# A change to a kernel

A Trainium2 kernel in raw Bass. Each change is traced through the code before it is run; then its result is given, and at the end why.

## The inputs

The reference program's inputs, by name, type and shape:

~~~text
x: float32 [16, 256, 512]
ctx_1024: float32 [16, 256, 256]
mask_BxS2_bf1: bool [16, 256]
L0_xattn_Wq: float32 [512, 2048]
L0_xattn_Wk: float32 [256, 1024]
L0_xattn_Wv: float32 [256, 1024]
L0_xattn_Wo: float32 [2048, 512]
L0_ffn_gate_w: float32 [32, 512]
L0_ffn_gate_bias: float32 [32]
L0_ffn_w1: float32 [32, 512, 256]
L0_ffn_w2: float32 [32, 256, 512]
L0_ffn_w3: float32 [32, 512, 256]
L0_ffn_shared_gate: float32 [512, 512]
L0_ffn_shared_up: float32 [512, 512]
L0_ffn_shared_down: float32 [512, 512]
~~~

## The kernel

This version passes the check below. Parts that the changes do not touch are left out, as marked.

~~~python
from contextlib import ExitStack
import numpy as np
import concourse.bass as bass
import concourse.mybir as mybir
F32, F16, U32, U8 = mybir.dt.float32, mybir.dt.float16, mybir.dt.uint32, mybir.dt.uint8
ALU = mybir.AluOpType
ACT = mybir.ActivationFunctionType
AX = mybir.AxisListType
P = 128
B, T, D = 16, 256, 512
S, DC = 256, 256
HEADS, KV, HD = 16, 8, 128
PAIR = HEADS // KV
E, TOPK, GROUPS, TOPG = 32, 4, 4, 2
F, FS = 256, 512
ROUTE_SCALE = 2.0
CAP = 2 * (2 * 256 * TOPK // E)
N = B * T
EPG = E // GROUPS
TB, SB, KD, KC, FB, FSB = T // P, S // P, D // P, DC // P, F // P, FS // P
TURNS = B * KV
assert CAP == P
W_S = 64.0
X_S = 64.0
C_S = 16.0
V_S = 16.0
P_S = 1024.0
HS_S = 64.0
HE_S = 16.0
MASKED = 1e30
LN_EPS = 1e-5
SCORE_SCALE = 1.0 / float(np.sqrt(np.float32(HD)))
# ... lines 33 to 35 left out
class Queue:
    def __init__(self):
        self.steps, self.seen = [], {}
    def wait(self, *marks):
        for mark in marks:
            if mark is None:
                continue
            signal, value = mark
            if self.seen.get(id(signal), 0) < value:
                self.seen[id(signal)] = value
                self.steps.append(lambda eng, h=signal.handle, v=value: eng.wait_ge(h, v))
    def do(self, build, signal=None, by=1):
        if signal is None:
            self.steps.append(build)
            return None
        self.steps.append(lambda eng, h=signal.handle: build(eng).then_inc(h, by))
        signal.value += by
        return (signal, signal.value)
# ... lines 54 to 61 left out
def build(nc, x, ctx_t, mask, mask_cols, wq, wk, wv, wo, gate_t, gate_bias, w1, w2, w3,
          shared_gate, shared_up, shared_down, out):
    stack = ExitStack()
    with stack:
        def sbuf(name, shape, dt=F32):
            return stack.enter_context(nc.sbuf_tensor(name, [P] + list(shape), dt))
# ... lines 68 to 72 left out
        def signal(name):
            return Signal(stack.enter_context(nc.semaphore(name)))
        xn2_rows = nc.dram_tensor("xn2_rows", (N + CAP, D), F32, kind="Internal").ap()
        slot_table = nc.dram_tensor("slot_table", (CAP * E, 2), U32, kind="Internal").ap()
# ... lines 77 to 89 left out
        CHUNK = 2048
        weight_in = [sbuf(f"weight_in{n}", [CHUNK]) for n in range(2)]
        x_in = [sbuf(f"x_in{n}", [TB, D]) for n in range(2)]
        normed = sbuf("normed", [TB, D])
        xn_t = [split(f"xn_t{n}", [KD, T]) for n in range(2)]
# ... lines 95 to 110 left out
        mean_var = sbuf("mean_var", [TB, 2])
        var_eps = sbuf("var_eps", [TB])
        rstd = sbuf("rstd", [TB])
        minus_half = sbuf("minus_half", [TB])
        x1 = sbuf("x1", [TB, D])
        xn2 = sbuf("xn2", [TB, D])
        xn2_t = split("xn2_t", [KD, T])
# ... lines 118 to 123 left out
        score = sbuf("score", [TB, E])
# ... lines 125 to 133 left out
        chosen = sbuf("chosen", [TB, TOPK])
# ... lines 135 to 137 left out
        weight = sbuf("weight", [TB, TOPK])
# ... lines 139 to 144 left out
        position = sbuf("position", [TB, E])
        my_position = sbuf("my_position", [TB, TOPK])
# ... lines 147 to 150 left out
        blank = sbuf("blank", [E, 2], U32)
        EW = KD * 2 * F + FB * D
        AHEAD = 3
# ... lines 154 to 163 left out
        def bank(name):
            return stack.enter_context(nc.psum_tensor(name, [P, 512], F32))
# ... lines 166 to 170 left out
        bank_free = {}
# ... lines 172 to 178 left out
        dve_stats, pool_rstd, dve_normed = signal("dve_stats"), signal("pool_rstd"), signal("dve_normed")
        dve_residual, act_fn, dve_glu = signal("dve_residual"), signal("act_fn"), signal("dve_glu")
# ... lines 181 to 192 left out
        mark = {}
        def load(signal_, dst, src, *after):
            sync.wait(*after)
            return sync.do(lambda e: e.dma_start(dst, src), signal_, 16)
        def product(dst, a, b, first, last):
            pe.do(lambda e: e.matmul(dst, a.hi, b.hi, start=first, stop=False))
            pe.do(lambda e: e.matmul(dst, a.hi, b.lo, start=False, stop=False))
            final = lambda e: e.matmul(dst, a.lo, b.hi, start=False, stop=last)
            return final
        def products(dst, pairs, sig=None, first=True, last=True):
            for n, (a, b) in enumerate(pairs):
                final = product(dst, a, b, first and n == 0, last and n == len(pairs) - 1)
                end = n == len(pairs) - 1
                m = pe.do(final, sig if end else None)
            return m
        def split_psum(src, dst, scale, ready, vector_scale=None):
            s = scale if vector_scale is None else vector_scale
            act.wait(ready)
            hi = act.do(lambda e: e.activation(dst.hi, src, ACT.Copy, scale=s), act_hi)
            dve.wait(hi)
            return dve.do(lambda e: e.scalar_tensor_tensor(dst.lo, src, s, dst.hi, ALU.mult, ALU.subtract), dve_lo)
        def split_sbuf(src, dst, scale, ready, free=None):
            pool.wait(ready, free)
            hi = pool.do(lambda e: e.tensor_scalar(dst.hi, src, scale, 1.0, ALU.mult, ALU.mult), pool_hi)
            dve.wait(ready, free, hi)
            return dve.do(lambda e: e.scalar_tensor_tensor(dst.lo, src, scale, dst.hi, ALU.mult, ALU.subtract), dve_lo)
        def constants():
            pool.do(lambda e: e.memset(ident[:, :], 0.0), consts)
            pool.do(lambda e: e.memset(earlier[:, :], 1.0), consts)
            pool.do(lambda e: e.memset(lower[:, :, :], 1.0), consts)
            pool.do(lambda e: e.memset(xn2[:, 0, :], 0.0), consts)
            pool.do(lambda e: e.memset(blank[:, :, 1], 0), consts)
            m = pool.do(lambda e: e.memset(minus_half[:, :], -0.5), consts)
            pool.wait(m)
# ... lines 227 to 234 left out
            pool.do(lambda e: e.iota(expert_no[:, :], pattern=[[1, E]], base=0, channel_multiplier=0,
                                     allow_small_or_imprecise_dtypes=True), consts)
            m = pool.do(lambda e: e.iota(blank[:, :, 0], pattern=[[0, E]], base=N, channel_multiplier=1), consts)
            mark["consts"] = m
            for q in (pool, dve, pe, act):
# ... lines 240 to 248 left out
        def blank_rows():
            load(out_blank, slot_table.rearrange("(p e) c -> p (e c)", e=E), blank[:, :, :].rearrange("p e c -> p (e c)"),
                 mark["consts"])
            load(out_blank, xn2_rows[N:N + CAP, :], xn2[:, 0, :])
            load(out_blank, out[N:N + CAP, :], xn2[:, 0, :])
            mark["blank"] = (out_blank, out_blank.value)
        weight_jobs = []
        def weight_job(name, dst, src, rows, cols):
            weight_jobs.append((name, dst, src, rows, cols))
        def rows_of(w):
            return w.rearrange("(k p) n -> p k n", p=P)
        def plan_weights():
            weight_job("wk", wk_s, rows_of(wk), KC, KV * HD)
            weight_job(("wq", 0), wq_s[:, :, 0:512], rows_of(wq)[:, :, 0:512], KD, 512)
            weight_job("wv", wv_s, rows_of(wv), KC, KV * HD)
            for c in range(4):
                if c:
                    weight_job(("wq", c), wq_s[:, :, c * 512:(c + 1) * 512], rows_of(wq)[:, :, c * 512:(c + 1) * 512], KD, 512)
                weight_job(("wo", c), wo_s[:, 4 * c:4 * c + 4, :], rows_of(wo)[:, 4 * c:4 * c + 4, :], 4, D)
            weight_job("gate", gate_s, rows_of(gate_t), KD, E)
            weight_job("sg", sg_s, rows_of(shared_gate), KD, FS)
            weight_job("su", su_s, rows_of(shared_up), KD, FS)
            weight_job("sd", sd_s, rows_of(shared_down), FSB, D)
        loaded, prepared = [0], [0]
        def load_weight():
            if loaded[0] == len(weight_jobs):
                return
            n = loaded[0]
            name, dst, src, rows, cols = weight_jobs[n]
            buf = weight_in[n % 2][:, 0:rows * cols].rearrange("p (k n) -> p k n", k=rows)
            mark["in", name] = load(in_weight[n % 2], buf, src, mark.get(("weight_free", n % 2)))
            loaded[0] += 1
        def prepare_weight():
            if prepared[0] == len(weight_jobs):
                return
            n = prepared[0]
            name, dst, src, rows, cols = weight_jobs[n]
            buf = weight_in[n % 2][:, 0:rows * cols].rearrange("p (k n) -> p k n", k=rows)
            mark[name] = mark["weight_free", n % 2] = split_sbuf(buf, dst, W_S, mark["in", name])
            prepared[0] += 1
            load_weight()
        def load_x(b):
            mark["x", b] = load(in_x[b % 2], x_in[b % 2][:, :, :],
                                x[b * T:(b + 1) * T, :].rearrange("(t p) d -> p t d", p=P), mark.get(("x1", b - 2)))
        def load_ctx(b):
            mark["ctx_in", b] = load(in_ctx, ctx_in[:, :, :], ctx_t[:, b * S:(b + 1) * S].rearrange("(k p) s -> p k s", p=P),
                                     mark.get(("ctx", b - 1)))
        def prepare_ctx(b):
            mark["ctx", b] = split_sbuf(ctx_in[:, :, :], ctx_s[b % 2], C_S, mark["ctx_in", b],
                                        mark.get(("key_pe", (b - 1) * KV - 1)))
        def load_mask(b):
            mark["mask_in", b] = load(in_mask, mask_in[:, :], mask[b:b + 1, :].broadcast_to([P, S]),
                                      mark.get(("mask", b - 1)))
        def prepare_mask(b):
            pool.wait(mark["mask_in", b], mark.get(("max", (b - 1) * KV - 1)))
            mark["mask", b] = pool.do(lambda e: e.tensor_scalar(mask_add[b % 2][:, :], mask_in[:, :], -1.0, MASKED,
                                                                ALU.add, ALU.mult), pool_mask)
        def layer_norm(src, dst, ready, free):
            dve.wait(ready, mark.get("rstd"))
            for t in range(TB):
                m = dve.do(lambda e, t=t: e.bn_stats(stats[:, t, :], src[:, t, :]), dve_stats)
            dve.wait(m)
            for t in range(TB):
                m = dve.do(lambda e, t=t: e.bn_aggr(mean_var[:, t, :], stats[:, t, :]), dve_stats)
            pool.wait(m, mark.get("normed_last"))
            m = pool.do(lambda e: e.tensor_scalar(var_eps[:, :], mean_var[:, :, 1], LN_EPS, 1.0, ALU.add, ALU.mult), pool_rstd)
            pool.wait(m)
            m = mark["rstd"] = pool.do(lambda e: e.tensor_tensor(rstd[:, :], var_eps[:, :], minus_half[:, :], ALU.pow), pool_rstd)
            def apply():
                dve.wait(m, *free)
                for t in range(TB):
                    r = dve.do(lambda e, t=t: e.tensor_scalar(dst[:, t, :], src[:, t, :], mean_var[:, t, 0:1], rstd[:, t:t + 1],
                                                              ALU.subtract, ALU.mult), dve_normed)
                mark["normed_last"] = r
                return r
            return apply
        def transpose_rows(src, dst, t, ready, free, scale):
            dstb = ps_fill[1]
            pe.wait(ready, bank_free.get("fill1"))
            for k in range(KD):
                m = pe.do(lambda e, k=k: e.transpose(dstb[:, k * P:(k + 1) * P], src[:, t, k * P:(k + 1) * P], ident[:, :]),
                          pe_fill if k == KD - 1 else None)
            act.wait(*free)
            r = split_psum(dstb[:, :].rearrange("p (k t) -> p k t", k=KD), dst[:, :, t * P:(t + 1) * P], scale, m)
            bank_free["fill1"] = r
            return r
        def query(i, h):
            b, g = divmod(i, KV)
            pe.wait(mark["xn_t", b], mark["wq", g // 2], bank_free.get("query"))
            n = (g * PAIR + h) * HD
            m = products(ps_query[:, h * T:(h + 1) * T],
                         [(wq_s[:, k, n:n + HD], xn_t[b % 2][:, k, :]) for k in range(KD)],
                         pe_query if h == PAIR - 1 else None)
            if h < PAIR - 1:
                return
            act.wait(mark.get(("score_pe", i - 1)))
            mark["query_pe", i] = m
            mark["query", i] = bank_free["query"] = split_psum(ps_query[:, :], q_t, 1.0 / (W_S * X_S), m)
        def key(i):
            b, g = divmod(i, KV)
            pe.wait(mark["ctx", b], mark["wk"], bank_free.get("fill0"))
            m = products(ps_fill[0][:, 0:S], [(wk_s[:, k, g * HD:(g + 1) * HD], ctx_s[b % 2][:, k, :]) for k in range(KC)], pe_key)
            mark["key_pe", i] = m
            act.wait(mark.get(("score_pe", i - 1)))
            mark["key", i] = bank_free["fill0"] = split_psum(ps_fill[0][:, 0:S], k_t, 1.0 / (W_S * C_S), m)
        def value(b, half, s):
            cols = slice(half * 512, (half + 1) * 512)
            pe.wait(mark["ctx", b], mark["wv"], bank_free.get("fill1"))
            m = products(ps_fill[1][:, :], [(ctx_s[b % 2][:, k, s * P:(s + 1) * P], wv_s[:, k, cols]) for k in range(KC)], pe_fill)
            act.wait(mark.get(("head_pe", (b - 1) * KV - 1)))
            n = b * SB + s
            mark["value", b, half, s] = bank_free["fill1"] = split_psum(
                ps_fill[1][:, :], v_s[b % 2][:, s, cols], None, m, vector_scale=value_scale[:, n:n + 1])
        def scores(i):
            pe.wait(mark["query", i], mark["key", i], bank_free.get("score"))
            for h in range(PAIR):
                for t in range(TB):
                    c = h * T + t * P
                    m = products(ps_score[h][:, t * S:(t + 1) * S], [(q_t[:, c:c + P], k_t)],
                                 pe_score if t == TB - 1 else None)
                mark["score_pe", i, h] = m
            mark["score_pe", i] = m
        def softmax_exp(i):
            b = i // KV
            dve.wait(mark["mask", b], mark.get(("trans_pe", i - 1)))
            for c in range(PAIR * TB):
                h, t = divmod(c, TB)
                dve.wait(mark["score_pe", i, h])
                m = dve.do(lambda e, c=c, h=h, t=t: e.tensor_tensor_reduce(
                    out=probs[:, c, :], in0=ps_score[h][:, t * S:(t + 1) * S], in1=mask_add[b % 2][:, :],
                    scale=-SCORE_SCALE, scalar=3e38, op0=ALU.add, op1=ALU.min, accum_out=neg_max[:, c:c + 1]), dve_max)
                act.wait(m)
                a = act.do(lambda e, c=c: e.activation(probs[:, c, :], probs[:, c, :], ACT.Exp, bias=neg_max[:, c:c + 1],
                                                       scale=-1.0, accum_out=prob_sum[:, c:c + 1]), act_exp)
            mark["max", i] = bank_free["score"] = m
            mark["exp", i] = a
        def softmax_norm(i):
            dve.wait(mark["exp", i], mark.get(("norm", i - 1)))
            r = dve.do(lambda e: e.reciprocal(prob_inv[:, :], prob_sum[:, :]), dve_inv)
            pool.wait(r)
            for c in range(PAIR * TB):
                m = pool.do(lambda e, c=c: e.tensor_scalar(probs[:, c, :], probs[:, c, :], prob_inv[:, c:c + 1], P_S,
                                                           ALU.mult, ALU.mult), pool_norm)
            mark["norm", i] = m
        def transpose_probs(i):
            pe.wait(mark["norm", i], bank_free.get("fill0"), bank_free.get("fill1"))
            ms = []
            for s in range(SB):
                for c in range(PAIR * TB):
                    m = pe.do(lambda e, s=s, c=c: e.transpose(ps_fill[s][:, c * P:(c + 1) * P], probs[:, c, s * P:(s + 1) * P],
                                                              ident[:, :]), pe_trans if c == PAIR * TB - 1 else None)
                ms.append(m)
            mark["trans_pe", i] = ms[-1]
            act.wait(mark.get(("head_pe", i - 1)))
            for s in range(SB):
                mark["probs", i] = bank_free[f"fill{s}"] = split_psum(ps_fill[s][:, :], p_t[:, s, :], 1.0, ms[s])
        def attend(i):
            b, g = divmod(i, KV)
            pe.wait(mark["probs", i], mark["value", b, g // 4, 0], mark["value", b, g // 4, 1], bank_free.get("head"))
            m = products(ps_head[:, :], [(v_s[b % 2][:, s, g * HD:(g + 1) * HD], p_t[:, s, :]) for s in range(SB)], pe_head)
            mark["head_pe", i] = m
            act.wait(mark.get(("out_pe", i - 1)))
            mark["head", i] = bank_free["head"] = split_psum(ps_head[:, :], o_t, 1.0 / P_S, m)
        def project(i):
            b, g = divmod(i, KV)
            pe.wait(mark["head", i], mark["wo", g // 2], bank_free.get("out") if g == 0 else None)
            for t in range(TB):
                m = products(ps_out[t][:, :], [(o_t[:, h * T + t * P:h * T + (t + 1) * P], wo_s[:, g * PAIR + h, :])
                                               for h in range(PAIR)],
                             pe_out if t == TB - 1 else None, first=g == 0, last=g == KV - 1)
            mark["out_pe", i] = m
        def residual(b):
            dve.wait(mark["out_pe", b * KV + KV - 1], mark["x", b], mark.get(("rows_out", b - 1)))
            for t in range(TB):
                m = dve.do(lambda e, t=t: e.scalar_tensor_tensor(x1[:, t, :], ps_out[t][:, :], 1.0 / (V_S * W_S),
                                                                 x_in[b % 2][:, t, :], ALU.mult, ALU.add), dve_residual)
            mark["x1", b] = bank_free["out"] = m
        def gate(b):
            pe.wait(mark["xn2_t", b], mark["gate"], bank_free.get("fill1"))
            for t in range(TB):
                m = products(ps_fill[1][:, t * E:(t + 1) * E],
                             [(xn2_t[:, k, t * P:(t + 1) * P], gate_s[:, k, :]) for k in range(KD)],
                             pe_fill if t == TB - 1 else None)
            act.wait(m)
            m = act.do(lambda e: e.activation(exp_neg[:, :, :], ps_fill[1][:, 0:TB * E].rearrange("p (t e) -> p t e", e=E),
                                              ACT.Exp, scale=-1.0 / (W_S * X_S)), act_fn)
            bank_free["fill1"] = mark["exp_neg", b] = m
        def chain(build_):
            m = dve.do(build_, dve_route)
            dve.wait(m)
            return m
        def choose(b):
            dve.wait(mark["exp_neg", b])
            chain(lambda e: e.tensor_scalar(exp_neg[:, :, :], exp_neg[:, :, :], 1.0, None, ALU.add))
            chain(lambda e: e.reciprocal(score[:, :, :], exp_neg[:, :, :]))
            mark["score_read", b] = chain(lambda e: e.tensor_tensor(
                biased[:, :, :], score[:, :, :], bias_row[:, :].unsqueeze(1).broadcast_to([P, TB, E]), ALU.add))
            flat = biased[:, :, :].rearrange("p t e -> p (t e)")
            for g in range(TB * GROUPS):
                m = dve.do(lambda e, g=g: e.max(group_top[:, g, :], flat[:, g * EPG:(g + 1) * EPG]), dve_route)
            dve.wait(m)
            top = group_top[:, :, :].rearrange("p (t g) k -> p t g k", t=TB)
            chain(lambda e: e.tensor_tensor(group_score[:, :, :], top[:, :, :, 0], top[:, :, :, 1], ALU.add))
            full = [P, TB, GROUPS, GROUPS]
            mine = group_score[:, :, :].unsqueeze(3).broadcast_to(full)
            other = group_score[:, :, :].unsqueeze(2).broadcast_to(full)
            dve.do(lambda e: e.tensor_tensor(beats[:, :, :, :], other, mine, ALU.is_gt))
            chain(lambda e: e.tensor_tensor(ties[:, :, :, :], other, mine, ALU.is_equal))
            chain(lambda e: e.tensor_tensor(ties[:, :, :, :], ties[:, :, :, :],
                                            lower[:, :, :].unsqueeze(1).broadcast_to(full), ALU.mult))
            chain(lambda e: e.tensor_tensor(beats[:, :, :, :], beats[:, :, :, :], ties[:, :, :, :], ALU.add))
            chain(lambda e: e.reduce_sum(group_rank[:, :, :], beats[:, :, :, :], AX.X))
            chain(lambda e: e.tensor_scalar(group_rank[:, :, :], group_rank[:, :, :], float(TOPG), None, ALU.is_lt))
            by_group = biased[:, :, :].rearrange("p t (g e) -> p (t g) e", g=GROUPS)
            chain(lambda e: e.tensor_tensor(by_group, by_group, group_rank[:, :, :].rearrange("p t g -> p (t g)")
                                            .unsqueeze(2).broadcast_to([P, TB * GROUPS, EPG]), ALU.mult))
            for t in range(TB):
                m = dve.do(lambda e, t=t: e.max(top8[:, t, :], biased[:, t, :]), dve_route)
            dve.wait(m)
            for t in range(TB):
                m = dve.do(lambda e, t=t: e.max_index(top8_at[:, t, :], top8[:, t, :], biased[:, t, :]), dve_route)
            dve.wait(m)
            chain(lambda e: e.tensor_copy(chosen[:, :, :], top8_at[:, :, 0:TOPK]))
            for t in range(TB):
                m = dve.do(lambda e, t=t: e.tensor_tensor(
                    one_hot[:, t, :, :], expert_no[:, :].unsqueeze(1).broadcast_to([P, TOPK, E]),
                    chosen[:, t, :].unsqueeze(2).broadcast_to([P, TOPK, E]), ALU.is_equal), dve_route)
            dve.wait(m, mark.get(("rank_pe", b - 1)))
            def count_uses(e):
                with nc.allow_low_precision(reason="0 and 1 are exact in float16"):
                    return e.reduce_sum(uses[:, :, :], one_hot[:, :, :, :].rearrange("p t k e -> p t e k"), AX.X)
            mark["uses", b] = dve.do(count_uses, dve_route)
            pick(score, weight)
            chain(lambda e: e.reduce_sum(weight_sum[:, :], weight[:, :, :], AX.X))
            chain(lambda e: e.tensor_scalar(weight_sum[:, :], weight_sum[:, :], 1e-20, None, ALU.add))
            chain(lambda e: e.reciprocal(weight_inv[:, :], weight_sum[:, :]))
            chain(lambda e: e.tensor_scalar(weight_inv[:, :], weight_inv[:, :], ROUTE_SCALE, None, ALU.mult))
            dve.wait(mark.get(("scattered", b - 2)))
            mark["weight", b] = dve.do(lambda e: e.tensor_tensor(
                entry[b % 2][:, :, :, 1].bitcast(F32), weight[:, :, :], weight_inv[:, :].unsqueeze(2).broadcast_to([P, TB, TOPK]),
                ALU.mult), dve_route)
        def pick(table_, dst):
            for t in range(TB):
                m = dve.do(lambda e, t=t: e.tensor_tensor(
                    picked[:, t, :, :], one_hot[:, t, :, :], table_[:, t, :].unsqueeze(1).broadcast_to([P, TOPK, E]), ALU.mult),
                    dve_route)
            dve.wait(m)
            chain(lambda e: e.reduce_sum(dst[:, :, :], picked[:, :, :, :], AX.X))
        def rank(b):
            ps = ps_fill[1]
            pe.wait(mark["uses", b], bank_free.get("fill1"))
            for t in range(TB):
                for u in range(t + 1):
                    pe.do(lambda e, t=t, u=u: e.matmul(ps[:, t * E:(t + 1) * E], (earlier if u == t else ones)[:, :],
                                                       uses[:, u, :], start=u == 0, stop=u == t))
            for u in range(TB):
                m = pe.do(lambda e, u=u: e.matmul(ps[:, TB * E:(TB + 1) * E], ones[:, :], uses[:, u, :], start=u == 0,
                                                  stop=u == TB - 1), pe_fill if u == TB - 1 else None)
            mark["rank_pe", b] = m
        def place(b):
            ps = ps_fill[1]
            dve.wait(mark["rank_pe", b])
            chain(lambda e: e.tensor_tensor(position[:, :, :], ps[:, 0:TB * E].rearrange("p (t e) -> p t e", e=E),
                                            taken[:, :].unsqueeze(1).broadcast_to([P, TB, E]), ALU.add))
            bank_free["fill1"] = chain(lambda e: e.tensor_tensor(taken[:, :], ps[:, TB * E:(TB + 1) * E], taken[:, :], ALU.add))
            pick(position, my_position)
            chain(lambda e: e.scalar_tensor_tensor(slot_f[:, :, :], my_position[:, :, :], float(E), chosen[:, :, :],
                                                   ALU.mult, ALU.add))
            mark["slot", b] = dve.do(lambda e: e.tensor_copy(slot_at[b % 2][:, :, :], slot_f[:, :, :]), dve_route)
        def record(b):
            pool.wait(mark.get(("scattered", b - 2)))
            pool.do(lambda e: e.iota(entry[b % 2][:, :, :, 0], pattern=[[P, TB], [0, TOPK]], base=b * T, channel_multiplier=1),
                    pool_entry)
            pool.wait((pool_entry, pool_entry.value), mark["weight", b], mark["slot", b], mark["blank"])
            for t in range(TB):
                for k in range(TOPK):
                    m = pool.do(lambda e, t=t, k=k: e.indirect_dma_start(
                        slot_table, bass.IndirectOffsetOnAxis(ap=slot_at[b % 2][:, t, k:k + 1], axis=0),
                        entry[b % 2][:, t, k, :], None, bounds_check=CAP * E - 1, oob_is_err=False), scattered[b % 2], 16)
            mark["scattered", b] = m
        def swiglu(g_psum, u_psum, dst, scale, ready, free):
            k = 1.0 / (W_S * X_S)
            act.wait(ready, mark.get("glu_last"))
            m = act.do(lambda e: e.activation(tanh_g[:, :], g_psum, ACT.Tanh, scale=0.5 * k), act_fn)
            dve.wait(m)
            m = dve.do(lambda e: e.scalar_tensor_tensor(gated[:, :], tanh_g[:, :], 1.0, g_psum, ALU.add, ALU.mult), dve_glu)
            dve.wait(m, *free)
            m = dve.do(lambda e: e.scalar_tensor_tensor(dst, gated[:, :], 0.5 * k * k * scale, u_psum, ALU.mult, ALU.mult), dve_glu)
            mark["glu_last"] = m
            return m
        def shared_up_part(b, f):
            pe.wait(mark["xn2_t", b], mark["sg"], mark["su"], bank_free.get("fill1"))
            for n, w in enumerate((sg_s, su_s)):
                m = products(ps_fill[1][:, n * T:(n + 1) * T], [(w[:, k, f * P:(f + 1) * P], xn2_t[:, k, :]) for k in range(KD)],
                             pe_fill if n else None)
            mark["xn2_t_read", b] = m
            m = swiglu(ps_fill[1][:, 0:T], ps_fill[1][:, T:2 * T], hidden[:, :], HS_S, m, [mark.get("hidden_read")])
            bank_free["fill1"] = m
            pool.wait(m, mark.get(("shared_pe", b - 1)))
            m = pool.do(lambda e: e.tensor_scalar(h_t.hi[:, f, :], hidden[:, :], 1.0, 1.0, ALU.mult, ALU.mult), pool_hi)
            pool.wait(m)
            mark["hidden", b] = mark["hidden_read"] = pool.do(
                lambda e: e.tensor_tensor(h_t.lo[:, f, :], hidden[:, :], h_t.hi[:, f, :], ALU.subtract), pool_hi)
        def shared_down_part(b, t):
            pe.wait(mark["hidden", b], mark["sd"], bank_free.get("fill1"))
            m = products(ps_fill[1][:, :], [(h_t[:, f, t * P:(t + 1) * P], sd_s[:, f, :]) for f in range(FSB)], pe_fill)
            mark["shared_pe", b] = m
            dve.wait(m, mark["x1", b])
            m = bank_free["fill1"] = dve.do(lambda e: e.scalar_tensor_tensor(
                x1[:, t, :], ps_fill[1][:, :], 1.0 / (HS_S * W_S), x1[:, t, :], ALU.mult, ALU.add), dve_residual)
            r = b * T + t * P
            mark["rows_out", b] = load(out_rows, out[r:r + P, :], x1[:, t, :], m)
        norms = {}
        def before_x(b):
            norms["x"] = layer_norm(x_in[b % 2], normed, mark["x", b], [mark.get(("xn_t", b - 1))])
        def apply_x(b):
            mark["normed", b] = norms["x"]()
        def x_t(b, t):
            mark["xn_t", b] = transpose_rows(normed, xn_t[b % 2], t, mark["normed", b],
                                             [mark.get(("query_pe", (b - 1) * KV - 1))], X_S)
        def before_xn2(b):
            norms["x1"] = layer_norm(x1, xn2, mark["x1", b],
                                     [mark.get(("xn2_out", b - 1)), mark.get(("xn2_t", b - 1)), mark["blank"]])
        def apply_xn2(b):
            m = mark["xn2", b] = norms["x1"]()
            mark["xn2_out", b] = load(out_xn2, xn2_rows[b * T:(b + 1) * T, :].rearrange("(t p) d -> p t d", p=P),
                                      xn2[:, :, :], m)
        def xn2_transposed(b, t):
            mark["xn2_t", b] = transpose_rows(xn2, xn2_t, t, mark["xn2", b], [mark.get(("xn2_t_read", b - 1))], X_S)
        def fillers(b, j):
            ahead, behind = b + 1 < B, 0 <= b - 1
            a, z = b + 1, b - 1
            none = lambda: None
            table_ = {
                0: [ahead and (lambda: value(a, 0, 0)), ahead and (lambda: value(a, 0, 1))],
                1: [ahead and (lambda: value(a, 1, 0)), ahead and (lambda: value(a, 1, 1))],
                2: [behind and (lambda: xn2_transposed(z, 0)), behind and (lambda: xn2_transposed(z, 1))],
                3: [behind and (lambda: gate(z)), behind and (lambda: shared_up_part(z, 0))],
                4: [ahead and (lambda: x_t(a, 0)), behind and (lambda: shared_up_part(z, 1))],
                5: [ahead and (lambda: x_t(a, 1)), behind and (lambda: shared_up_part(z, 2))],
                6: [behind and (lambda: (rank(z), place(z))), behind and (lambda: shared_up_part(z, 3))],
                7: [behind and (lambda: shared_down_part(z, 0)), behind and (lambda: shared_down_part(z, 1))],
            }
            return [f or none for f in table_[j]]
        def side_work(b, j):
            ahead, behind = b + 1 < B, 0 <= b - 1
            if j == 1:
                if behind:
                    before_xn2(b - 1)
                    apply_xn2(b - 1)
                if ahead:
                    load_x(b + 1)
                    load_mask(b + 1)
            if j == 2 and ahead:
                prepare_mask(b + 1)
                before_x(b + 1)
            if j == 3:
                if ahead:
                    apply_x(b + 1)
                if behind:
                    choose(b - 1)
            if j == 4 and b + 2 < B:
                load_ctx(b + 2)
            if j == 7:
                if behind:
                    record(b - 1)
                if b + 2 < B:
                    prepare_ctx(b + 2)
        def prologue():
            plan_weights()
            load_ctx(0)
# ... lines 620 to 624 left out
            blank_rows()
            prepare_ctx(0)
            load_ctx(1)
            prepare_weight()
            before_x(0)
            apply_x(0)
            for t in range(TB):
                x_t(0, t)
            key(0)
            prepare_weight()
            for h in range(PAIR):
                query(0, h)
            prepare_mask(0)
            prepare_ctx(1)
        prepare_at = {0: 2, 2: 2, 4: 2, 6: 2, 7: 1, 8: 1, 9: 1}
        def attention():
            for i in range(TURNS + 1):
                b, j = divmod(i, KV)
                if i < TURNS:
                    scores(i)
                    softmax_exp(i)
                if i == 0:
                    prepare_weight()
                if i == 0:
                    for half in range(2):
                        for s in range(SB):
                            value(0, half, s)
                if i + 1 < TURNS:
                    query(i + 1, 0)
                if i:
                    attend(i - 1)
                if i < TURNS:
                    softmax_norm(i)
                first, second = fillers(b, j) if i < TURNS else (lambda: None,) * 2
                first()
                if i + 1 < TURNS:
                    query(i + 1, 1)
                    key(i + 1)
                second()
                if i:
                    project(i - 1)
                for _ in range(prepare_at.get(i, 0)):
                    prepare_weight()
                if i < TURNS:
                    side_work(b, j)
                    transpose_probs(i)
                if i and j == 0:
                    residual(b - 1)
        def expert_views(n):
            w = expert_in[n % AHEAD]
            up = w[:, 0:KD * 2 * F].rearrange("p (k n) -> p k n", k=KD)
            down = w[:, KD * 2 * F:].rearrange("p (k n) -> p k n", k=FB)
            return up, down
        def load_expert(e_):
            up, down = expert_views(e_)
            after = [mark.get(("expert_split", e_ - AHEAD)), mark["query_pe", TURNS - 1], mark["key_pe", TURNS - 1]]
            sig = in_expert[e_ % AHEAD]
            load(sig, up[:, :, 0:F], w1[e_].rearrange("(p k) n -> p k n", p=P), *after)
            load(sig, up[:, :, F:2 * F], w3[e_].rearrange("(p k) n -> p k n", p=P))
            mark["expert_in", e_] = load(sig, down, w2[e_].rearrange("(p k) n -> p k n", p=P))
        def prepare_expert(e_, part):
            src, dst = expert_in[e_ % AHEAD], expert_w[e_ % AHEAD]
            third = EW // 3
            at = slice(part * third, (part + 1) * third)
            free = [mark.get(("expert_y_pe", e_ - AHEAD)), mark["out_pe", TURNS - 1]]
            if part < 2:
                act.wait(mark["expert_in", e_], *free)
                m = act.do(lambda e: e.activation(dst.hi[:, at], src[:, at], ACT.Copy, scale=W_S), act_hi)
            else:
                pool.wait(mark["expert_in", e_], *free)
                m = pool.do(lambda e: e.tensor_scalar(dst.hi[:, at], src[:, at], W_S, 1.0, ALU.mult, ALU.mult), pool_hi)
            dve.wait(mark["expert_in", e_], m, *free)
            mark["expert_split", e_] = dve.do(lambda e: e.scalar_tensor_tensor(
                dst.lo[:, at], src[:, at], W_S, dst.hi[:, at], ALU.mult, ALU.subtract), dve_lo)
        def load_table():
            m = load(in_table, table[:, :, :].rearrange("p e c -> p (e c)"), slot_table.rearrange("(p e) c -> p (e c)", e=E),
                     mark["scattered", B - 1], mark["scattered", B - 2])
            dve.wait(m)
            pool.wait(m)
            mark["slot_weight"] = dve.do(lambda e: e.tensor_scalar(slot_weight[:, :], table[:, :, 1].bitcast(F32),
                                                                   1.0 / (HE_S * W_S), None, ALU.mult), dve_route)
            act.wait(mark["slot_weight"])
        def gather(e_):
            pool.wait(mark.get(("rows_pe", e_ - 3)), mark["xn2_out", B - 1], mark["x1", B - 1], mark["x1", B - 2])
            mark["gathered", e_] = pool.do(lambda e: e.indirect_dma_start(
                rows_in[e_ % 3], None, xn2_rows, bass.IndirectOffsetOnAxis(ap=table[:, e_, 0:1], axis=0),
                bounds_check=N + CAP - 1, oob_is_err=True), gathered[e_ % 3], 16)
        def expert_rows(e_):
# ... lines 713 to 718 left out
            mark["rows_pe", e_] = m
            act.wait(mark.get(("expert_up_pe", e_ - 2)), mark["query_pe", TURNS - 1])
            mark["rows_t", e_] = bank_free[f"fill{e_ % 2}"] = split_psum(
                ps[:, :].rearrange("p (k c) -> p k c", k=KD), rows_t[e_ % 2][:, :, 0:P], X_S, m)
        def expert_up(e_):
            ps = ps_score[e_ % 2]
            w = expert_w[e_ % AHEAD][:, 0:KD * 2 * F]
            pe.wait(mark["rows_t", e_], mark["expert_split", e_], bank_free.get(f"up{e_ % 2}"), bank_free.get("score"))
            m = products(ps[:, :], [(rows_t[e_ % 2][:, k, 0:P], w[:, k * 2 * F:(k + 1) * 2 * F]) for k in range(KD)], pe_score)
            mark["expert_up_pe", e_] = m
# ... lines 729 to 754 left out
        def tail():
            z = B - 1
            for e_ in range(AHEAD):
                load_expert(e_)
            before_xn2(z)
            apply_xn2(z)
            for t in range(TB):
                xn2_transposed(z, t)
            gate(z)
            choose(z)
            shared_up_part(z, 0)
            rank(z)
            place(z)
            record(z)
            load_table()
            for e_ in range(3):
                gather(e_)
# ... lines 772 to 779 left out
        def experts():
# ... lines 781 to 800 left out
            pool.wait(mark["added", E - 1])
            sync.wait(mark["rows_out", B - 1], mark["xn2_out", B - 1], mark["blank"])
        prologue()
        attention()
# ... lines 805 to 812 left out
def kernel(x, ctx_1024, mask_BxS2_bf1, L0_xattn_Wq, L0_xattn_Wk, L0_xattn_Wv, L0_xattn_Wo, L0_ffn_gate_w, L0_ffn_gate_bias,
# ... lines 814 to 830 left out
    args = [nc.dram_tensor(k, a.shape, mybir.dt.from_np(a.dtype), kind="ExternalInput").ap() for k, a in arrays.items()]
    out = nc.dram_tensor("out_rows_dram", (N + CAP, D), F32, kind="ExternalOutput").ap()
# ... lines 833 to 836 left out
~~~

## The check

Each version is built for the chip and then run in the instruction-level simulator with its race detector on. The run must end, and the outputs must be finite and agree with the reference within bounds. A version can fail by a data race, a semaphore race, a deadlock, NaN or inf, wrong values, a read of memory that it has not written, or a refusal by the build. The simulator fills memory that was never written with NaN and refuses most reads of bytes that still belong to an earlier tile.

## Change 1, to the kernel above

~~~diff
--- before.py
+++ after.py
@@ -1,3 +1,4 @@
+from collections import deque
 from contextlib import ExitStack
 import numpy as np
 import concourse.bass as bass
@@ -216,6 +217,18 @@
             hi = pool.do(lambda e: e.tensor_scalar(dst.hi, src, scale, 1.0, ALU.mult, ALU.mult), pool_hi)
             dve.wait(ready, free, hi)
             return dve.do(lambda e: e.scalar_tensor_tensor(dst.lo, src, scale, dst.hi, ALU.mult, ALU.subtract), dve_lo)
+        side = deque()
+        def begin(name, pieces):
+            side.append((name, pieces))
+        def piece():
+            if side and next(side[0][1], "end") == "end":
+                side.popleft()
+                piece()
+        def finish(name):
+            while any(n == name for n, _ in side):
+                _, pieces = side.popleft()
+                for _ in pieces:
+                    pass
         def constants():
             pool.do(lambda e: e.memset(ident[:, :], 0.0), consts)
             pool.do(lambda e: e.memset(earlier[:, :], 1.0), consts)
@@ -279,14 +292,16 @@
             mark["in", name] = load(in_weight[n % 2], buf, src, mark.get(("weight_free", n % 2)))
             loaded[0] += 1
         def prepare_weight():
-            if prepared[0] == len(weight_jobs):
-                return
             n = prepared[0]
             name, dst, src, rows, cols = weight_jobs[n]
             buf = weight_in[n % 2][:, 0:rows * cols].rearrange("p (k n) -> p k n", k=rows)
-            mark[name] = mark["weight_free", n % 2] = split_sbuf(buf, dst, W_S, mark["in", name])
             prepared[0] += 1
+            for k in range(rows):
+                mark[name] = mark["weight_free", n % 2] = split_sbuf(buf[:, k], dst[:, k], W_S, mark["in", name])
+                if k < rows - 1:
+                    yield
             load_weight()
+            yield
         def load_x(b):
             mark["x", b] = load(in_x[b % 2], x_in[b % 2][:, :, :],
                                 x[b * T:(b + 1) * T, :].rearrange("(t p) d -> p t d", p=P), mark.get(("x1", b - 2)))
@@ -307,6 +322,8 @@
             dve.wait(ready, mark.get("rstd"))
             for t in range(TB):
                 m = dve.do(lambda e, t=t: e.bn_stats(stats[:, t, :], src[:, t, :]), dve_stats)
+                if t < TB - 1:
+                    yield
             dve.wait(m)
             for t in range(TB):
                 m = dve.do(lambda e, t=t: e.bn_aggr(mean_var[:, t, :], stats[:, t, :]), dve_stats)
@@ -314,14 +331,12 @@
             m = pool.do(lambda e: e.tensor_scalar(var_eps[:, :], mean_var[:, :, 1], LN_EPS, 1.0, ALU.add, ALU.mult), pool_rstd)
             pool.wait(m)
             m = mark["rstd"] = pool.do(lambda e: e.tensor_tensor(rstd[:, :], var_eps[:, :], minus_half[:, :], ALU.pow), pool_rstd)
-            def apply():
-                dve.wait(m, *free)
-                for t in range(TB):
-                    r = dve.do(lambda e, t=t: e.tensor_scalar(dst[:, t, :], src[:, t, :], mean_var[:, t, 0:1], rstd[:, t:t + 1],
-                                                              ALU.subtract, ALU.mult), dve_normed)
-                mark["normed_last"] = r
-                return r
-            return apply
+            yield
+            yield
+            dve.wait(m, *free)
+            for t in range(TB):
+                mark["normed_last"] = dve.do(lambda e, t=t: e.tensor_scalar(
+                    dst[:, t, :], src[:, t, :], mean_var[:, t, 0:1], rstd[:, t:t + 1], ALU.subtract, ALU.mult), dve_normed)
         def transpose_rows(src, dst, t, ready, free, scale):
             dstb = ps_fill[1]
             pe.wait(ready, bank_free.get("fill1"))
@@ -422,7 +437,8 @@
             for t in range(TB):
                 m = dve.do(lambda e, t=t: e.scalar_tensor_tensor(x1[:, t, :], ps_out[t][:, :], 1.0 / (V_S * W_S),
                                                                  x_in[b % 2][:, t, :], ALU.mult, ALU.add), dve_residual)
-            mark["x1", b] = bank_free["out"] = m
+                mark["x1", b] = bank_free["out"] = m
+                yield
         def gate(b):
             pe.wait(mark["xn2_t", b], mark["gate"], bank_free.get("fill1"))
             for t in range(TB):
@@ -443,12 +459,15 @@
             chain(lambda e: e.reciprocal(score[:, :, :], exp_neg[:, :, :]))
             mark["score_read", b] = chain(lambda e: e.tensor_tensor(
                 biased[:, :, :], score[:, :, :], bias_row[:, :].unsqueeze(1).broadcast_to([P, TB, E]), ALU.add))
+            yield
             flat = biased[:, :, :].rearrange("p t e -> p (t e)")
             for g in range(TB * GROUPS):
                 m = dve.do(lambda e, g=g: e.max(group_top[:, g, :], flat[:, g * EPG:(g + 1) * EPG]), dve_route)
             dve.wait(m)
+            yield
             top = group_top[:, :, :].rearrange("p (t g) k -> p t g k", t=TB)
             chain(lambda e: e.tensor_tensor(group_score[:, :, :], top[:, :, :, 0], top[:, :, :, 1], ALU.add))
+            yield
             full = [P, TB, GROUPS, GROUPS]
             mine = group_score[:, :, :].unsqueeze(3).broadcast_to(full)
             other = group_score[:, :, :].unsqueeze(2).broadcast_to(full)
@@ -457,42 +476,52 @@
             chain(lambda e: e.tensor_tensor(ties[:, :, :, :], ties[:, :, :, :],
                                             lower[:, :, :].unsqueeze(1).broadcast_to(full), ALU.mult))
             chain(lambda e: e.tensor_tensor(beats[:, :, :, :], beats[:, :, :, :], ties[:, :, :, :], ALU.add))
+            yield
             chain(lambda e: e.reduce_sum(group_rank[:, :, :], beats[:, :, :, :], AX.X))
             chain(lambda e: e.tensor_scalar(group_rank[:, :, :], group_rank[:, :, :], float(TOPG), None, ALU.is_lt))
+            yield
             by_group = biased[:, :, :].rearrange("p t (g e) -> p (t g) e", g=GROUPS)
             chain(lambda e: e.tensor_tensor(by_group, by_group, group_rank[:, :, :].rearrange("p t g -> p (t g)")
                                             .unsqueeze(2).broadcast_to([P, TB * GROUPS, EPG]), ALU.mult))
             for t in range(TB):
                 m = dve.do(lambda e, t=t: e.max(top8[:, t, :], biased[:, t, :]), dve_route)
             dve.wait(m)
+            yield
             for t in range(TB):
                 m = dve.do(lambda e, t=t: e.max_index(top8_at[:, t, :], top8[:, t, :], biased[:, t, :]), dve_route)
             dve.wait(m)
+            yield
             chain(lambda e: e.tensor_copy(chosen[:, :, :], top8_at[:, :, 0:TOPK]))
             for t in range(TB):
                 m = dve.do(lambda e, t=t: e.tensor_tensor(
                     one_hot[:, t, :, :], expert_no[:, :].unsqueeze(1).broadcast_to([P, TOPK, E]),
                     chosen[:, t, :].unsqueeze(2).broadcast_to([P, TOPK, E]), ALU.is_equal), dve_route)
+            yield
             dve.wait(m, mark.get(("rank_pe", b - 1)))
             def count_uses(e):
                 with nc.allow_low_precision(reason="0 and 1 are exact in float16"):
                     return e.reduce_sum(uses[:, :, :], one_hot[:, :, :, :].rearrange("p t k e -> p t e k"), AX.X)
             mark["uses", b] = dve.do(count_uses, dve_route)
-            pick(score, weight)
+            yield
+            yield from pick(score, weight)
+            yield
             chain(lambda e: e.reduce_sum(weight_sum[:, :], weight[:, :, :], AX.X))
             chain(lambda e: e.tensor_scalar(weight_sum[:, :], weight_sum[:, :], 1e-20, None, ALU.add))
             chain(lambda e: e.reciprocal(weight_inv[:, :], weight_sum[:, :]))
             chain(lambda e: e.tensor_scalar(weight_inv[:, :], weight_inv[:, :], ROUTE_SCALE, None, ALU.mult))
+            yield
             dve.wait(mark.get(("scattered", b - 2)))
             mark["weight", b] = dve.do(lambda e: e.tensor_tensor(
                 entry[b % 2][:, :, :, 1].bitcast(F32), weight[:, :, :], weight_inv[:, :].unsqueeze(2).broadcast_to([P, TB, TOPK]),
                 ALU.mult), dve_route)
+            yield
         def pick(table_, dst):
             for t in range(TB):
                 m = dve.do(lambda e, t=t: e.tensor_tensor(
                     picked[:, t, :, :], one_hot[:, t, :, :], table_[:, t, :].unsqueeze(1).broadcast_to([P, TOPK, E]), ALU.mult),
                     dve_route)
             dve.wait(m)
+            yield
             chain(lambda e: e.reduce_sum(dst[:, :, :], picked[:, :, :, :], AX.X))
         def rank(b):
             ps = ps_fill[1]
@@ -511,10 +540,12 @@
             chain(lambda e: e.tensor_tensor(position[:, :, :], ps[:, 0:TB * E].rearrange("p (t e) -> p t e", e=E),
                                             taken[:, :].unsqueeze(1).broadcast_to([P, TB, E]), ALU.add))
             bank_free["fill1"] = chain(lambda e: e.tensor_tensor(taken[:, :], ps[:, TB * E:(TB + 1) * E], taken[:, :], ALU.add))
-            pick(position, my_position)
+        def find_slots(b):
+            yield from pick(position, my_position)
             chain(lambda e: e.scalar_tensor_tensor(slot_f[:, :, :], my_position[:, :, :], float(E), chosen[:, :, :],
                                                    ALU.mult, ALU.add))
             mark["slot", b] = dve.do(lambda e: e.tensor_copy(slot_at[b % 2][:, :, :], slot_f[:, :, :]), dve_route)
+            yield
         def record(b):
             pool.wait(mark.get(("scattered", b - 2)))
             pool.do(lambda e: e.iota(entry[b % 2][:, :, :, 0], pattern=[[P, TB], [0, TOPK]], base=b * T, channel_multiplier=1),
@@ -558,21 +589,20 @@
                 x1[:, t, :], ps_fill[1][:, :], 1.0 / (HS_S * W_S), x1[:, t, :], ALU.mult, ALU.add), dve_residual)
             r = b * T + t * P
             mark["rows_out", b] = load(out_rows, out[r:r + P, :], x1[:, t, :], m)
-        norms = {}
-        def before_x(b):
-            norms["x"] = layer_norm(x_in[b % 2], normed, mark["x", b], [mark.get(("xn_t", b - 1))])
-        def apply_x(b):
-            mark["normed", b] = norms["x"]()
+        def normalise_x(b):
+            yield from layer_norm(x_in[b % 2], normed, mark["x", b], [mark.get(("xn_t", b - 1))])
+            mark["normed", b] = mark["normed_last"]
+            yield
         def x_t(b, t):
             mark["xn_t", b] = transpose_rows(normed, xn_t[b % 2], t, mark["normed", b],
                                              [mark.get(("query_pe", (b - 1) * KV - 1))], X_S)
-        def before_xn2(b):
-            norms["x1"] = layer_norm(x1, xn2, mark["x1", b],
-                                     [mark.get(("xn2_out", b - 1)), mark.get(("xn2_t", b - 1)), mark["blank"]])
-        def apply_xn2(b):
-            m = mark["xn2", b] = norms["x1"]()
+        def normalise_x1(b):
+            yield from layer_norm(x1, xn2, mark["x1", b],
+                                  [mark.get(("xn2_out", b - 1)), mark.get(("xn2_t", b - 1)), mark["blank"]])
+            m = mark["xn2", b] = mark["normed_last"]
             mark["xn2_out", b] = load(out_xn2, xn2_rows[b * T:(b + 1) * T, :].rearrange("(t p) d -> p t d", p=P),
                                       xn2[:, :, :], m)
+            yield
         def xn2_transposed(b, t):
             mark["xn2_t", b] = transpose_rows(xn2, xn2_t, t, mark["xn2", b], [mark.get(("xn2_t_read", b - 1))], X_S)
         def fillers(b, j):
@@ -590,30 +620,20 @@
                 7: [behind and (lambda: shared_down_part(z, 0)), behind and (lambda: shared_down_part(z, 1))],
             }
             return [f or none for f in table_[j]]
-        def side_work(b, j):
+        def begin_side_work(b, j):
             ahead, behind = b + 1 < B, 0 <= b - 1
             if j == 1:
                 if behind:
-                    before_xn2(b - 1)
-                    apply_xn2(b - 1)
+                    begin("x1 normed", normalise_x1(b - 1))
                 if ahead:
                     load_x(b + 1)
                     load_mask(b + 1)
             if j == 2 and ahead:
                 prepare_mask(b + 1)
-                before_x(b + 1)
-            if j == 3:
-                if ahead:
-                    apply_x(b + 1)
-                if behind:
-                    choose(b - 1)
+                begin("x normed", normalise_x(b + 1))
             if j == 4 and b + 2 < B:
                 load_ctx(b + 2)
-            if j == 7:
-                if behind:
-                    record(b - 1)
-                if b + 2 < B:
-                    prepare_ctx(b + 2)
+        before_fillers = {2: "x1 normed", 4: "x normed", 6: "chosen", 1: "residual"}
         def prologue():
             plan_weights()
             load_ctx(0)
@@ -625,13 +645,14 @@
             blank_rows()
             prepare_ctx(0)
             load_ctx(1)
-            prepare_weight()
-            before_x(0)
-            apply_x(0)
+            begin("wk", prepare_weight())
+            begin("x", normalise_x(0))
+            finish("x")
             for t in range(TB):
                 x_t(0, t)
             key(0)
-            prepare_weight()
+            begin("wq", prepare_weight())
+            finish("wq")
             for h in range(PAIR):
                 query(0, h)
             prepare_mask(0)
@@ -640,36 +661,57 @@
         def attention():
             for i in range(TURNS + 1):
                 b, j = divmod(i, KV)
+                for _ in range(prepare_at.get(i, 0) + (i == 0)):
+                    begin("weight", prepare_weight())
+                    if i == 0 and "wv" not in mark:
+                        finish("weight")
                 if i < TURNS:
+                    begin_side_work(b, j)
                     scores(i)
                     softmax_exp(i)
-                if i == 0:
-                    prepare_weight()
                 if i == 0:
                     for half in range(2):
                         for s in range(SB):
                             value(0, half, s)
                 if i + 1 < TURNS:
                     query(i + 1, 0)
+                piece()
                 if i:
                     attend(i - 1)
                 if i < TURNS:
                     softmax_norm(i)
+                if j in before_fillers:
+                    finish(before_fillers[j])
                 first, second = fillers(b, j) if i < TURNS else (lambda: None,) * 2
                 first()
+                if i < TURNS and b and j == 3:
+                    begin("chosen", choose(b - 1))
+                if i < TURNS and b and j == 6:
+                    begin("slots", find_slots(b - 1))
+                piece()
                 if i + 1 < TURNS:
                     query(i + 1, 1)
+                    piece()
                     key(i + 1)
+                piece()
                 second()
+                piece()
                 if i:
                     project(i - 1)
-                for _ in range(prepare_at.get(i, 0)):
-                    prepare_weight()
+                piece()
+                if i < TURNS and j == 7:
+                    if b:
+                        finish("slots")
+                        record(b - 1)
+                    if b + 2 < B:
+                        prepare_ctx(b + 2)
+                if prepare_at.get(i, 0):
+                    finish("weight")
                 if i < TURNS:
-                    side_work(b, j)
                     transpose_probs(i)
                 if i and j == 0:
-                    residual(b - 1)
+                    begin("residual", residual(b - 1))
+                piece()
         def expert_views(n):
             w = expert_in[n % AHEAD]
             up = w[:, 0:KD * 2 * F].rearrange("p (k n) -> p k n", k=KD)
@@ -756,15 +798,19 @@
             z = B - 1
             for e_ in range(AHEAD):
                 load_expert(e_)
-            before_xn2(z)
-            apply_xn2(z)
+            finish("residual")
+            begin("x1 normed", normalise_x1(z))
+            finish("x1 normed")
             for t in range(TB):
                 xn2_transposed(z, t)
             gate(z)
-            choose(z)
+            begin("chosen", choose(z))
+            finish("chosen")
             shared_up_part(z, 0)
             rank(z)
             place(z)
+            begin("slots", find_slots(z))
+            finish("slots")
             record(z)
             load_table()
             for e_ in range(3):
~~~

### Trace

1. The hunks in order:
   - The import of `deque`.
   - A FIFO `side` with `begin`, `piece` and `finish`, acting at build time only.
   - `prepare_weight` becomes a generator splitting per row `k` (`weight_in`, weight splits, `pool_hi`, `dve_lo`) and loses its early return.
   - `layer_norm` becomes a generator (`stats`, `mean_var`, `var_eps`, `rstd`, `normed` or `xn2`).
   - `residual` sets `mark["x1", b]` and `bank_free["out"]` inside its `t` loop and yields (`x1`, `x_in`, `ps_out`).
   - `choose` and `pick` yield between routing operations, and `place` hands its tail to `find_slots`.
   - `normalise_x` and `normalise_x1` replace the before/apply pairs.
   - `begin_side_work` moves ahead of `scores(i)` and still issues `load_x` and `load_mask` at j = 1. The work of j = 7 moves into `attention`.
   - Prologue, `attention` and `tail` call the generators through the deque.

2. Deque mechanics. `next(side[0][1], "end") == "end"` is false for a yielded `None`. An exhausted generator is popped and the next one gets its piece. `finish(name)` drains from the head until no entry of that name remains. Only the head ever advances, so generators run strictly in the order they were begun. Two layer norms therefore cannot interleave in `stats` or `mean_var`.

3. Can a queue deadlock? Every `wait` uses a mark whose `do` was already appended. The build order is thus one valid serial order across all queues, and no cycle exists in the printed lines.

4. Weight jobs: wk, wq0, wv, wo0, wq1, wo1, wq2, wo2, wq3, wo3, gate, sg, su, sd make 14.
   - Calls: 2 in the prologue, 3 at i = 0, 2 each at i = 2, 4 and 6, and 1 each at 7, 8 and 9, which is 14. The lost early return is never needed.
   - At i = 0 the first begin is wv, finished at once because `"wv" not in mark`. The next two stay queued until `finish("weight")`.
   - Could `mark["wq", 1]` be used half set? `query(2, 0)` is built at i = 1, after `finish("weight")` of i = 0. wq2 (ready at i = 2, used at i = 3) and wq3 (4, used at 5) also hold. wo3 is ready at i = 6 and used by `project(6)` at i = 7.
   - `load_weight()` runs only after the last row, so the buffer's free mark is the last `dve_lo`, and each DVE split waited for its pool `hi`. This closes.

5. Residual, with b = 1 as the first trip that has something behind it. At i = 8 (b = 1, j = 0) the su job is finished by `finish("weight")`, leaving the deque empty. After `transpose_probs(8)` come `begin("residual", residual(0))` and `piece()`. That piece appends the DVE waits, then the operation for t = 0, which reads `x_in[0][:, 0, :]`. It sets `mark["x1", 0]` to that operation's `dve_residual` value, 1 (no earlier printed increment), and yields. The operation for t = 1 is not yet in the DVE queue.

6. Question: who uses `mark["x1", 0]` before t = 1 is appended? At i = 9 (j = 1) the loop begins the sd weight and calls `begin_side_work(1, 1)`. That calls `load_x(2)`, which writes `x_in[2 % 2][:, :, :]`, all of `x_in[0]`, after `mark.get(("x1", b - 2))`, which is `("x1", 0)`. The value found is `(dve_residual, 1)`, the t = 0 operation only. The whole buffer, row block t = 1 included, is then overwritten by a DMA from the sync queue.

7. When is t = 1 appended? After `load_x(2)` the builder appends `scores(9)`, the four max operations of `softmax_exp(9)`, each behind `mark["score_pe", 9, h]`, and `query(10, 0)`. The first `piece()` then appends the t = 1 operation, which reads `x_in[0][:, 1, :]` and makes `dve_residual` 2. `finish("residual")` follows too late: the DMA's wait value is already fixed at 1.

8. Is there another ordering? For the read to precede the DMA, sync would have to wait for t = 1 or something after it. Sync entries before `load_x(2)` were built earlier and can name only earlier increments. For the DMA to precede the read, DVE would have to wait on `mark["x", 2]`; the residual waited on `mark["x", 0]` once, at its start. `mark["x", 2]` is first waited for by `normalise_x(2)`, begun at j = 2. The two accesses are unordered both ways, and the DMA can run while DVE is still held by the scores. The old code built all of `residual(b - 1)` before the next step, so its mark covered both reads.

9. The same occurs at later trips. At b = 2, `residual(1)` has had its t = 0 piece at j = 0, and `load_x(3)` writes `x_in[1]` behind that mark alone. At b = 14, `load_x(15)` does so again. At b = 15, `ahead` is false and no load follows. At b = 0, `load_x(1)` finds no mark and needs none, since `x_in[1]` has no earlier reader.

10. Other users of the partial marks. `bank_free["out"]` is read by `project` with g = 0 at j = 1, after `finish("residual")`. `normalise_x1` starts behind the residual in the FIFO, and its argument `mark["x1", b]` is looked up on its first `next`, so it gets the final value. `tail` calls `finish("residual")` before it begins. These close.

11. Layer norm. `xn2_transposed` at j = 2 follows `finish("x1 normed")`, and `x_t` at j = 4 follows `finish("x normed")`. The rstd wait keeps bn_stats behind the pool reads, and `pool.wait(m, mark.get("normed_last"))` keeps `rstd` until the previous apply is done. These close.

12. Routing. `choose` is begun at j = 3 after `gate(z)` has set `mark["exp_neg", z]`, and is finished before `rank` at j = 6. `find_slots` is begun after `place` and finished before `record` at j = 7. `picked`, `one_hot` and `chosen` keep one user at a time. `mark["weight", b]` exists before `record`. No operand or dtype changes beyond per-row slices of SBUF tensors, so engine legality is unaffected. The definition behind `dst[:, k]` is left out, but passing lines already index these splits.

13. Finding. The reload of `x_in[b % 2]` waits for only the first half of the residual's reads, because the mark is published after t = 0 while the load is built between the pieces. It does not depend on timing: no happens-before edge exists on any schedule, first at i = 9. The Trainium skill says engines are unsynchronised except through semaphores, and that unsynced concurrent access to the same memory is a real hazard. Wrong values could follow from the same overlap, but the race detector meets the unordered pair first. The forecast is a data race on `x_in`.

Verdict before the run: it fails with a data race (chance of passing: 3 in 100).

### Result

The version failed with a data race.

~~~text
RaceCondition: Single-core race (core 0)
WRITE(x_in0) without proper synchronization with prior op READ(x_in0) which is DVE instruction #215, but this WRITE is only synchronized with DVE instructions through #206. The current op is SDMA packets on HWDGE queue of SP (qSPDynamicHW) engines 0,1,2,3,4,5,6,7,8,9,10,11,12,13,14,15 (#26 on engine 0).
Prior Instruction I-6316 : DVE TensorScalarPtr out=[dt.float32@x1_set+512:[[1024, 128], [1, 512]]] in=[dt.float32@ps_out1_set:[[512, 128], [1, 512]], 0.0009765625, dt.float32@x_in0_set+512:[[1024, 128], [1, 512]]] op0=AluOpType.mult reverse0=False op1=AluOpType.add reverse1=False apply_transpose=False is_tensor_scalar_addr=False is_scalar_tensor_tensor=True is_tensor_tensor_scan=False negate_second_output=False  update:S[dve_residual]++1
Current Instruction I-94 :  SP DMACopy wait:S[dve_residual]>=1 out=[dt.float32@x_in0_set:[[1024, 128], [512, 2], [1, 512]]] in=[dt.float32@x_set+262144:[[512, 128], [65536, 2], [1, 512]]] queue=qSPDynamicHW mode=Copy oob_is_err=True cce_op=AluOpType.bypass single_packet=False ant_dge_precooked=True  update:S[in_x0]+=16
~~~

## Trying a fix

Steps 6 to 8 already found this fault. The message's DMA, I-94, writes all of `x_in0` after `dve_residual>=1`, while I-6316, the t = 1 read, only then adds its increment. The load has to be built after `finish("residual")`; moving only `load_x` there keeps the residual in pieces.

~~~diff
--- before.py
+++ after.py
@@ -627,5 +627,4 @@
                     begin("x1 normed", normalise_x1(b - 1))
                 if ahead:
-                    load_x(b + 1)
                     load_mask(b + 1)
             if j == 2 and ahead:
@@ -683,4 +682,6 @@
                 if j in before_fillers:
                     finish(before_fillers[j])
+                if j == 1 and b + 1 < B:
+                    load_x(b + 1)
                 first, second = fillers(b, j) if i < TURNS else (lambda: None,) * 2
                 first()
~~~

At j = 1 `finish("residual")` has now built both reads, so `mark["x1", b - 1]` carries the second increment when `load_x(b + 1)` looks it up. `normalise_x(b + 1)` is begun at j = 2 and still finds `mark["x", b + 1]`. The sync queue keeps a valid build order, so no deadlock is expected, and no memory is added. Other partial marks are consumed after a finish or, like the weight buffer's free mark in step 4, only after the last row. The remaining risk is a later race that this stop hid, likely around left-out lines. Chance of passing: 88 in 100.

The patched version passed the check.

The pass confirms that moving `load_x(b + 1)` closes the race; nothing more was hidden from this check. It was not run on a chip. The patch cures the fault: the load now waits for both reads. The t = 1 read is built behind the four max operations of `softmax_exp(i)`, so the load can no longer run alongside those. "The load has to be built after `finish("residual")`" is too strong: the `piece()` after `query(i + 1, 0)` already builds t = 1.

## Why change 1 failed

The rule that decides is in the Trainium skill, page "Trainium Architecture — The Big Picture": engines synchronise only through semaphores, and unsynced access to the same memory is a real hazard. In the kernel before change 1, all of `residual(b - 1)` was built, and its mark set after the loop, before the next turn's `load_x`. A chip would be exposed too: if the DMA landed first, t = 1 would add batch 2's rows (not run).

The trace in hindsight. The forecast was right, and steps 5 to 8 decided it.

Recounted: 2 + 3 + 6 + 3 gives 14 weight jobs, matching the list. `PAIR * TB` gives four max operations. The affected loads are those of b = 1 to 14, since b = 15 loads nothing further and b = 0 finds no mark. Two side remarks are false, without effect on the forecast. In step 4 the two remaining jobs of i = 0 do not both stay queued until `finish("weight")`: six `piece()` calls come before it, the first four build the four rows of wo0, and the fifth pops it and starts wq1. In step 5 the su job, also four rows, is likewise popped by the fifth `piece()` of i = 8, so `finish("weight")` finds nothing left; the deque is empty as stated.

Step 12 leans on the left-out `split` definition for `dst[:, k]`. The patched version keeps those slices and the generators, which settles that doubt for this check.

To carry over. When a function that publishes a completion mark is cut into pieces, check each consumer that looks the mark up between pieces: a reload of a shared buffer must be ordered after that buffer's last read. Where the mark is what orders it, as here, it must be looked up only once it covers that read.
